# Cross-attention with residual, layer norm and a ternary-weight routed feed-forward network

A Trainium2 kernel in raw Bass, and a series of changes to it. Each change is traced through the code, then its result is given.

The loop `slots` runs b from -1 to 16, and each slot holds 16 units that overlap three stages: the front (projections and weight quantisation) of batch b+1, the attention of batch b and the tail (output projection, layer norm, router, shared feed-forward) of batch b-1. In each unit PE computes scores into `S`, transposes probabilities into `PT` and weighs values into `O`, all in two banks each, while front jobs share the bank `FB` and tail jobs share `TBK`. ACT computes the Exp and most high parts, DVE the maxima, most low parts and statistics, Pool the powers and some elementwise work, and SP the loads and the stacking of `q_st` and `k_st`. Only counting semaphores such as `f_full`, `f_hi`, `t_full` and `pt_lo_ready` order the engines against each other, with wait values computed from g, f and t. After the slots, tokens are gathered from `rows`, passed through their experts and scattered to `out`.

## The inputs

The reference program's inputs, by name, type and shape:

~~~text
x: float32 [16, 256, 256]
ctx_1024: float32 [16, 256, 256]
L0_xattn_Wq1: float32 [256, 512]
L0_xattn_Wk1: float32 [256, 512]
L0_xattn_Wv1: float32 [256, 512]
L0_xattn_Wk2: float32 [256, 512]
L0_xattn_Wv2: float32 [256, 512]
L0_xattn_Wo: float32 [512, 256]
L0_xattn_bo: float32 [256]
L0_ffn_shared_w1: float32 [512, 256]
L0_ffn_shared_w2: float32 [256, 512]
L0_ffn_expert_w1: float32 [8, 512, 256]
L0_ffn_expert_w2: float32 [8, 256, 512]
L0_ffn_router_w: float32 [8, 256]
L0_ffn_ln_gamma: float32 [256]
L0_ffn_ln_beta: float32 [256]
~~~

## The kernel

This version passes the check below. Parts that the changes do not touch are left out, as marked.

~~~python
from contextlib import ExitStack
import concourse.bass as bass
from concourse import mybir
F32 = mybir.dt.float32
F16 = mybir.dt.float16
F32R = mybir.dt.float32r
I32 = mybir.dt.int32
U32 = mybir.dt.uint32
ALU = mybir.AluOpType
ACT = mybir.ActivationFunctionType
AX = mybir.AxisListType
P = 128
B, T, D = 16, 256, 256
HEADS, DH = 8, 64
INNER = HEADS * DH
KEYS = 2 * T
DC = D // P
IC = INNER // P
TB = T // P
KB = KEYS // P
UNITS = TB * HEADS
VW = DH + 1
E, FW = 8, 512
FC = FW // P
EPS = 1e-5
QSCALE = DH ** -0.5
HSCALE = 16.0
RSCALE = 64.0
TILES = B * TB
SLOTS = TILES + E
RING = 4
ABSENT = 8192
FC_CTX, V2, V3, FC_X, Q0, Q1, K0, K1, K2, K3, V0, V1, QUANT = range(13)
FRONT_AT = {0: FC_CTX, 2: V2, 3: V3, 4: FC_X, 5: Q0, 6: Q1, 7: K0, 8: K1, 9: K2, 10: K3, 11: V0, 12: V1, 15: QUANT}
FRONT = 13
SPLIT = 12
OT0, WO0, OT1, WO1, HT, ROUTER, UP0, UP1, DOWN = range(9)
TAIL_AT = {1: OT0, 3: WO0, 4: OT1, 6: WO1, 9: HT, 10: ROUTER, 11: UP0, 12: UP1, 15: DOWN}
TAIL = 9
SHARED_Q = 2
PREP = 3
def xattn_ffn(nc, x, ctx_in, wq1, wk1, wv1, wk2, wv2, wo, bo, sw1, sw2, ew1, ew2, router_w, gamma, beta, out):
    rows = nc.dram_tensor("rows", [B * T, 2 * D], F32, kind="Internal").ap()
    with ExitStack() as ctx:
        def sb(name, shape, dt):
            return ctx.enter_context(nc.sbuf_tensor(name, shape, dt))
        def bank(name):
            return ctx.enter_context(nc.psum_tensor(name, [P, 512], F32))
        def sem(name):
            return ctx.enter_context(nc.semaphore(name))
# ... lines 51 to 115 left out
        S = [bank("S0"), bank("S1")]
        PT = [bank("PT0"), bank("PT1")]
        O = [bank("O0"), bank("O1")]
        FB = bank("FB")
        TBK = bank("TBK")
# ... lines 121 to 211 left out
        def at_least(eng, s, value):
            if isinstance(value, int) and value <= 0:
                return
            eng.wait_ge(s, value)
        def slots(eng, body):
            for b in range(-1, 2):
                body(b, b % 2, (b + 1) // 2)
            with eng.Fori(1, B // 2 - 1) as i:
                body(i * 2, 0, i)
                body(i * 2 + 1, 1, i + 1)
            for b in range(B - 2, B + 1):
                body(b, b % 2, (b + 1) // 2)
        def is_static(b):
            return isinstance(b, int)
        def has_front(b):
            return not is_static(b) or b + 1 < B
        def has_attention(b):
            return not is_static(b) or 0 <= b < B
        def has_tail(b):
            return not is_static(b) or b >= 1
        def units_of(b):
            return range(UNITS)
# ... lines 234 to 321 left out
            def body(b, par, e):
                f, t, fp = b + 1, b - 1, 1 - par
                if has_front(b):
                    at_least(sp, tern_ready, f + SHARED_Q)
                    src = (ew1_v if fp == 0 else ew2_v)[bass.ds(e, 1)].rearrange("e p c d -> p (e c) d")
                    sp.dma_start(raw_up if fp == 0 else raw_down, src).then_inc(raw_loaded, 16)
                    if not is_static(b) or f + 1 < B:
                        nb = bass.ds(f + 1, 1)
                        sp.wait_ge(f_full, f * FRONT + SHARED_Q + FC_CTX + 1)
                        sp.dma_start(c_in[:, :, :], c_v[nb].rearrange("b p t d -> p (b t) d")).then_inc(c_loaded, 16)
                        sp.wait_ge(x1_ready, f + 1)
                        sp.dma_start(x_in[:, :, :], x_v[nb].rearrange("b p t d -> p (b t) d")).then_inc(x_loaded, 16)
                    for s in range(2):
                        sp.wait_ge(f_lo, f * SPLIT + Q0 + s + 1)
                        for odd in range(2):
                            for half in range(2):
                                sp.dma_start(q_st[fp][half * DH:(half + 1) * DH, 4 * s + odd:4 * s + odd + 3:2, :, :],
                                             q_stage[s][odd * DH:(odd + 1) * DH, :, :, :]).then_inc(q_stacked[s], 16)
                    for c in range(IC):
                        sp.wait_ge(f_lo, f * SPLIT + K0 + c + 1)
                        for odd in range(2):
                            for half in range(2):
                                sp.dma_start(k_st[fp][half * DH:(half + 1) * DH, 2 * c + odd, :],
                                             k_stage[c % 2][odd * DH:(odd + 1) * DH, half, :])\
                                    .then_inc(k_stacked[c % 2], 16)
                if has_tail(b):
                    if not is_static(b) or t + 1 < B:
                        sp.wait_ge(x2_ready, t * 2 + 2)
                        sp.dma_start(xb[:, :, :], x_v[bass.ds(t + 1, 1)].rearrange("b p t d -> p (b t) d"))\
                            .then_inc(xr_loaded, 16)
                    sp.wait_ge(r_ready, t + 1)
                    sp.dma_start(rows_v[bass.ds(t, 1)].rearrange("b p t d -> p (b t) d"), row[:, :, :])\
                        .then_inc(rows_stored, 16)
            slots(sp, body)
        @block.gpsimd
        def _(pool):
# ... lines 358 to 373 left out
            def body(b, par, e):
                f, t = b + 1, b - 1
                if has_front(b):
                    pool.wait_ge(ve1_ready, f + 1)
                    g.tensor_tensor(rs1[:, :], ve1[:, :], minus_half[:, :], ALU.pow).then_inc(rs1_ready, 1)
                if has_tail(b):
                    pool.wait_ge(xr_loaded, (t + 1) * 16)
                    if is_static(b) and b == 1:
                        pool.wait_ge(prep_free, PREP)
                    g.tensor_tensor(xb[:, :, :], xb[:, :, :], bo_row[:, :].unsqueeze(1).broadcast_to([P, TB, D]),
                                    ALU.add).then_inc(xb_ready, 1)
                    pool.wait_ge(ve2_ready, t + 1)
                    g.tensor_tensor(rs2[:, :], ve2[:, :], minus_half[:, :], ALU.pow).then_inc(rs2_ready, 1)
                    pool.wait_ge(h_hi_ready, t + 1)
                    g.tensor_tensor(ht_lo[:, :, :], ht[:, :, :], ht_hi[:, :, :], ALU.subtract).then_inc(h_lo_ready, 1)
                    for j in range(2):
                        pool.wait_ge(gate_ready, t * 2 + j + 1)
                        sc = up_scale[:, E, 2 * j:2 * j + 2].unsqueeze(2).broadcast_to([P, 2, T])
                        g.tensor_tensor(gate[j][:, :, :], gate[j][:, :, :], sc, ALU.mult).then_inc(gated, 1)
                        pool.wait_ge(g_hi_ready, t * 2 + j + 1)
                        g.tensor_tensor(g_lo[:, 2 * j:2 * j + 2, :], gate[j][:, :, :], g_hi[:, 2 * j:2 * j + 2, :],
                                        ALU.subtract).then_inc(g_lo_ready, 1)
                    pool.wait_ge(shared_ready, t + 1)
                    g.tensor_tensor(row[:, :, 0:D], row[:, :, 0:D], x2[:, :, :], ALU.add).then_inc(r_ready, 1)
            slots(pool, body)
            pool.wait_ge(rows_stored, 16 * B)
            g.iota(iota_lane, [[1, P]], base=0, channel_multiplier=0,
                   allow_small_or_imprecise_dtypes=True).then_inc(iota_ready, 1)
            g.iota(iota_tile, [[1, SLOTS]], base=0, channel_multiplier=0,
                   allow_small_or_imprecise_dtypes=True).then_inc(iota_ready, 1)
            g.iota(iota_tiles128, [[P, TILES]], base=0, channel_multiplier=0,
                   allow_small_or_imprecise_dtypes=True).then_inc(iota_ready, 1)
            g.iota(iota_tile1, [[1, TILES]], base=1, channel_multiplier=0,
                   allow_small_or_imprecise_dtypes=True).then_inc(iota_ready, 1)
            g.iota(iota_down, [[-1, E]], base=E, channel_multiplier=0,
                   allow_small_or_imprecise_dtypes=True).then_inc(iota_ready, 1)
            g.iota(iota_p, [[1, 1]], base=0, channel_multiplier=1,
                   allow_small_or_imprecise_dtypes=True).then_inc(iota_ready, 1)
            g.memset(ones32, 1.0).then_inc(iota_ready, 1)
            g.memset(row[:, :, :], 0.0).then_inc(zeroed, 1)
            pool.wait_ge(zeroed, 1)
            pool.wait_ge(table_ready, 1)
            def gather(a):
                if a >= RING:
                    pool.wait_ge(e_out, a - RING + 1)
                g.indirect_dma_start(out=g_rows[a % RING], out_offset=None, in_=rows,
                                     in_offset=bass.IndirectOffsetOnAxis(ap=slot_idx[:, a:a + 1], axis=0),
                                     bounds_check=B * T - 1, oob_is_err=False).then_inc(gathered[a % RING], 16)
            for a in range(RING):
                gather(a)
            for a in range(SLOTS):
                pool.wait_ge(e_y, a + 1)
                if a >= 2:
                    pool.wait_ge(stored[a % 2], 16 * (a // 2))
                g.tensor_tensor(e_res[a % 2], e_yv[a % 2], g_rows[a % RING][:, 0:D], ALU.add).then_inc(e_out, 1)
                pool.wait_ge(e_out, a + 1)
                g.indirect_dma_start(out=out, out_offset=bass.IndirectOffsetOnAxis(ap=slot_idx[:, a:a + 1], axis=0),
                                     in_=e_res[a % 2], in_offset=None,
                                     bounds_check=B * T - 1, oob_is_err=False).then_inc(stored[a % 2], 16)
                if a + RING < SLOTS:
                    gather(a + RING)
# ... lines 435 to 437 left out
        def _(act):
            a_ = nc.scalar.activation
            for n in range(5):
                act.wait_ge(weights_in, 16 * 6)
                a_(w_hi[:, n, :, :], landing[n].rearrange("p (c n) -> p c n", c=DC), ACT.Copy,
                   scale=QSCALE if n == WQ else 1.0).then_inc(w_hi_ready, 1)
            a_(wo_hi[:, :, :], landing[5].rearrange("p (c n) -> p c n", c=IC), ACT.Copy).then_inc(w_hi_ready, 1)
            def ternary_move(n, e, down):
                act.wait_ge(f_full, n[0])
                if down:
                    dst = down16[:, bass.ds(e, 1), :, :].rearrange("p a c d -> p (a c d)")
                else:
                    dst = up16[:, bass.ds(e, 1), :, :].rearrange("p a c f -> p (a c f)")
                a_(dst, fb16, ACT.Copy).then_inc(tern_moved, 1)
            ternary_move((1,), E, False)
            act.wait_ge(prep_full, 1)
            tbr = TBK[:, 0:DC * E].rearrange("p (c e) -> p c e", c=DC)
            a_(rw_hi[:, :, :], tbr, ACT.Copy, scale=RSCALE).then_inc(rw_hi_ready, 1)
            ternary_move((2,), E, True)
            act.wait_ge(prep_full, 2)
            a_(bo_row[:, :], TBK[:, 0:D], ACT.Copy).then_inc(prep_free, 1)
            act.wait_ge(prep_full, 3)
            a_(shared_row[:, :], TBK[:, 0:D], ACT.Copy).then_inc(prep_free, 1)
            act.wait_ge(gb_in, 32)
            act.wait_ge(half_up_ready, 1)
            def front_hi(b, par, e, j):
                f, fp = b + 1, 1 - par
                if j == QUANT:
                    ternary_move((f * FRONT + SHARED_Q + QUANT + 1,),
                                 e, fp == 1)
                    return
                act.wait_ge(f_full, f * FRONT + SHARED_Q + j + 1)
                if j in (FC_CTX, FC_X):
                    lo = T if j == FC_CTX else 0
                    a_(xt_hi[:, :, lo:lo + T], fb2, ACT.Copy).then_inc(f_hi, 1)
                elif j in (V0, V1, V2, V3):
                    jb = {V0: 0, V1: 1, V2: 2, V3: 3}[j]
                    a_(v_st[fp][:, 0, jb, :, 0:DH], fb_heads, ACT.Copy).then_inc(f_hi, 1)
                elif j in (Q0, Q1):
                    at_least(act, q_stacked[j - Q0], f * 64)
                    a_(q_stage[j - Q0][:, :, 0, :], fb2, ACT.Copy).then_inc(f_hi, 1)
                else:
                    c = j - K0
                    at_least(act, k_stacked[c % 2], f * 128 + 64 * (c // 2))
                    a_(k_stage[c % 2][:, 0, :], FB[:, :], ACT.Copy).then_inc(f_hi, 1)
            def tail_act(b, j):
                t = b - 1
                if j in (OT0, OT1):
                    act.wait_ge(t_full, t * TAIL + j + 1)
                    a_(ot_hi[:, :, :], TBK[:, :].rearrange("p (c t) -> p c t", c=IC), ACT.Copy)\
                        .then_inc(ot_hi_ready, 1)
                elif j == HT:
                    act.wait_ge(t_full, t * TAIL + j + 1)
                    for c in range(DC):
                        last = a_(ht[:, c, :], tb2[:, c, :], ACT.Identity, bias=gb[:, 1, c:c + 1], scale=gb[:, 0, c:c + 1])
                    last.then_inc(ht_ready, 1)
                    act.wait_ge(ht_ready, t + 1)
                    a_(ht_hi[:, :, :], ht[:, :, :], ACT.Copy).then_inc(h_hi_ready, 1)
                elif j == ROUTER:
                    act.wait_ge(t_full, t * TAIL + j + 1)
                    a_(logits[:, bass.ds(t * TB, TB), :], TBK[:, 0:TB * E].rearrange("p (t e) -> p t e", e=E),
                       ACT.Copy).then_inc(logits_ready, 1)
                elif j in (UP0, UP1):
                    act.wait_ge(t_full, t * TAIL + j + 1)
                    for c in range(2):
                        n = 2 * (j - UP0) + c
                        last = a_(th[:, c, :], tb2[:, c, :], ACT.Tanh, scale=half_up[:, n:n + 1])
                    last.then_inc(th_ready, 1)
            def body(b, par, e):
                for u in units_of(b):
                    g = b * UNITS + u
                    if has_attention(b):
                        act.wait_ge(max_ready, g + 1)
                        if not (is_static(b) and b == 0 and u < 2):
                            act.wait_ge(pt_ready, g - 1)
                        a_(probs[u % 2][:, :], S[u % 2][:, :], ACT.Exp, bias=neg_max[:, u % 4:u % 4 + 1])\
                            .then_inc(probs_ready, 1)
                    if (has_attention(b) and not (is_static(b) and b == 0 and u == 0)) or (is_static(b) and b == B and u == 0):
                        act.wait_ge(pt_ready, g)
                        if not (is_static(b) and b == 0 and u < 3):
                            act.wait_ge(pv_done, g - 2)
                        a_(pt_hi[(u + 1) % 2][:, :, :], PT[(u + 1) % 2][:, :].rearrange("p (k i) -> p k i", k=KB),
                           ACT.Copy).then_inc(pt_hi_ready, 1)
                    if has_front(b) and u in FRONT_AT:
                        front_hi(b, par, e, FRONT_AT[u])
                    if has_tail(b) and u in TAIL_AT:
                        tail_act(b, TAIL_AT[u])
            slots(act, body)
            act.wait_ge(dve_step, 2)
            a_(exps, exps, ACT.Exp, scale=1.0 / RSCALE).then_inc(exps_ready, 1)
            for n in range(4):
                act.wait_ge(rowscale_full, n + 1)
                a_(row_scales[:, 2 * n:2 * n + 2, :], FB[:, :].rearrange("p (e d) -> p e d", e=2), ACT.Copy)\
                    .then_inc(rowscale_free, 1)
            def split_ht(a, s):
                act.wait_ge(e_ht_full, a + 1)
# ... lines 534 to 540 left out
                if not (is_static(a) and a < 2):
                    act.wait_ge(e_up_full, a - 1)
                a_(e_hth[s], e_htf[s], ACT.Copy).then_inc(e_ht_hi, 1)
            def tanh_and_hi(a, s):
                act.wait_ge(e_u, a + 1)
                a_(e_tanh[s], e_up[s], ACT.Tanh, scale=1.0 / HSCALE).then_inc(e_th, 1)
                act.wait_ge(e_g, a + 1)
                if not (is_static(a) and a < 2):
                    act.wait_ge(e_down_full, a - 1)
                a_(e_gh[s], e_gate[s], ACT.Copy).then_inc(e_g_hi, 1)
            split_ht(0, 0)
            split_ht(1, 1)
# ... lines 553 to 564 left out
        def _(dve):
            v = nc.vector
            for n in range(5):
                dve.wait_ge(w_hi_ready, n + 1)
                v.scalar_tensor_tensor(w_lo[:, n, :, :].rearrange("p c n -> p (c n)"), landing[n],
                                       QSCALE if n == WQ else 1.0,
                                       w_hi[:, n, :, :].rearrange("p c n -> p (c n)").bitcast(F32),
                                       ALU.mult, ALU.subtract).then_inc(w_lo_ready, 1)
            dve.wait_ge(w_hi_ready, 6)
            v.tensor_tensor(wo_lo[:, :, :], landing[5].rearrange("p (c n) -> p c n", c=IC),
                            wo_hi[:, :, :].bitcast(F32), ALU.subtract).then_inc(w_lo_ready, 1)
            def quantise(n, e, down):
                cols, width = (DC, FW) if down else (FC, D)
                raw = raw_down if down else raw_up
                dve.wait_ge(raw_loaded, (n + 1) * 16)
                v.tensor_reduce(w_abs[:, 0:cols], raw, AX.X, ALU.add, apply_absolute_value=True).then_inc(abs_ready, 1)
                dve.wait_ge(abs_ready, n + 1)
                v.tensor_scalar(w_abs[:, 0:cols], w_abs[:, 0:cols], 1.0 / width, EPS, ALU.mult, ALU.max)\
                    .then_inc(scale_ready, 1)
                dve.wait_ge(scale_ready, n + 1)
                v.tensor_scalar(w_half[:, 0, 0:cols], w_abs[:, 0:cols], 0.5, None, ALU.mult).then_inc(half_ready, 1)
                v.tensor_scalar(w_half[:, 1, 0:cols], w_abs[:, 0:cols], -0.5, None, ALU.mult).then_inc(half_ready, 1)
                dst = (down_scale if down else up_scale)[:, bass.ds(e, 1), 0:cols].rearrange("p a c -> p (a c)")
                v.tensor_scalar(dst, w_abs[:, 0:cols], 1.0 / HSCALE if down else HSCALE / 2, None, ALU.mult)\
                    .then_inc(half_ready, 1)
                if is_static(n) and n == 0:
                    v.tensor_scalar(half_up[:, :], w_abs[:, :], 0.5, None, ALU.mult).then_inc(half_up_ready, 1)
                dve.wait_ge(half_ready, n * 3 + 3)
                at_least(dve, f_full, quant_job(n - 1))
                bc = [w_half[:, i, 0:cols].unsqueeze(2).broadcast_to([P, cols, 1024 // cols]) for i in range(2)]
                v.tensor_tensor(above[:, :].rearrange("p (c d) -> p c d", c=cols), raw, bc[0], ALU.is_gt)\
                    .then_inc(sign_ready, 1)
                v.tensor_tensor(under[:, :].rearrange("p (c d) -> p c d", c=cols), raw, bc[1], ALU.is_lt)\
                    .then_inc(sign_ready, 1)
                dve.wait_ge(sign_ready, n * 2 + 2)
                v.tensor_tensor(above[:, :], above[:, :], under[:, :], ALU.subtract).then_inc(tern_ready, 1)
            def quant_job(n):
                if is_static(n) and n < SHARED_Q:
                    return n + 1
                return (n - SHARED_Q) * FRONT + SHARED_Q + QUANT + 1
            quantise(0, E, False)
            dve.wait_ge(rw_hi_ready, 1)
            v.scalar_tensor_tensor(rw_lo[:, :, :].rearrange("p c e -> p (c e)"), TBK[:, 0:DC * E], RSCALE,
                                   rw_hi[:, :, :].rearrange("p c e -> p (c e)"), ALU.mult, ALU.subtract)\
                .then_inc(prep_free, 1)
            quantise(1, E, True)
            dve.wait_ge(half_ready, 6)
            for c in range(DC):
                v.tensor_scalar(diag[:, c, :], ident[:, :], down_scale[:, E, c:c + 1], None, ALU.mult)\
                    .then_inc(diag_ready, 1)
            def settle(s, value):
                dve.wait_ge(s, value)
                v.memset(pause[:, :], 0.0)
            def layernorm_front(b):
                f = b + 1
                dve.wait_ge(x_loaded, (f + 1) * 16)
                for i in range(TB):
                    v.bn_stats(st1[:, i, :], x_in[:, i, :]).then_inc(stats1, 1)
                settle(stats1, f * 2 + 2)
                for i in range(TB):
                    v.bn_aggr(mv1[:, i, :], st1[:, i, :]).then_inc(var1, 1)
                dve.wait_ge(var1, f * 2 + 2)
                v.tensor_scalar(ve1[:, :], mv1[:, :, 1], EPS, None, ALU.add).then_inc(ve1_ready, 1)
            def normalise_front(b):
                f = b + 1
                dve.wait_ge(rs1_ready, f + 1)
                for i in range(TB):
                    last = v.tensor_scalar(x1[:, i, :], x_in[:, i, :], mv1[:, i, 0:1], rs1[:, i:i + 1],
                                           ALU.subtract, ALU.mult)
                last.then_inc(x1_ready, 1)
            def front_lo(b, par, j):
                f, fp = b + 1, 1 - par
                if j == QUANT:
                    return
                n = j
                dve.wait_ge(f_hi, f * SPLIT + n + 1)
                if j in (FC_CTX, FC_X):
                    lo = T if j == FC_CTX else 0
                    v.tensor_tensor(xt_lo[:, :, lo:lo + T], fb2, xt_hi[:, :, lo:lo + T].bitcast(F32), ALU.subtract)\
                        .then_inc(f_lo, 1)
                elif j in (V0, V1, V2, V3):
                    jb = {V0: 0, V1: 1, V2: 2, V3: 3}[j]
                    v.tensor_tensor(v_st[fp][:, 1, jb, :, 0:DH], fb_heads, v_st[fp][:, 0, jb, :, 0:DH], ALU.subtract)\
                        .then_inc(f_lo, 1)
                elif j in (Q0, Q1):
                    s = j - Q0
                    v.tensor_tensor(q_stage[s][:, :, 1, :], fb2, q_stage[s][:, :, 0, :], ALU.subtract).then_inc(f_lo, 1)
                else:
                    s = (j - K0) % 2
                    v.tensor_tensor(k_stage[s][:, 1, :], FB[:, :], k_stage[s][:, 0, :], ALU.subtract).then_inc(f_lo, 1)
            def normalise_heads(n, k):
                o4 = O[k % 2][:, 0:4 * VW].rearrange("p (h d) -> p h d", h=4)
                dve.wait_ge(pv_done, (n + 1) * 4)
                v.reciprocal(inv_sum[:, :], o4[:, :, DH]).then_inc(inv_ready, 1)
                dve.wait_ge(inv_ready, n + 1)
                dst = o_sb[:, k // 2, (k % 2) * 4 * DH:(k % 2 + 1) * 4 * DH].rearrange("p (h d) -> p h d", h=4)
                v.tensor_tensor(dst, o4[:, :, 0:DH], inv_sum[:, :].unsqueeze(2).broadcast_to([P, 4, DH]), ALU.mult)\
                    .then_inc(normed, 1)
            def tail_dve(b, j):
                t = b - 1
                if j in (OT0, OT1):
                    dve.wait_ge(ot_hi_ready, t * 2 + (j == OT1) + 1)
                    v.tensor_tensor(ot_lo[:, :, :], TBK[:, :].rearrange("p (c t) -> p c t", c=IC),
                                    ot_hi[:, :, :].bitcast(F32), ALU.subtract).then_inc(ot_lo_ready, 1)
                elif j in (WO0, WO1):
                    i = int(j == WO1)
                    dve.wait_ge(t_full, t * TAIL + j + 1)
                    if i == 0:
                        dve.wait_ge(xb_ready, t + 1)
                        at_least(dve, r_ready, t)
                    v.tensor_tensor(x2[:, i, :], TBK[:, 0:D], xb[:, i, :], ALU.add).then_inc(x2_ready, 1)
                    dve.wait_ge(x2_ready, t * 2 + i + 1)
                    v.bn_stats(st2[:, i, :], x2[:, i, :]).then_inc(stats2, 1)
                    settle(stats2, t * 2 + i + 1)
                    v.bn_aggr(mv2[:, i, :], st2[:, i, :]).then_inc(var2, 1)
                    if i == TB - 1:
                        dve.wait_ge(var2, t * 2 + 2)
                        v.tensor_scalar(ve2[:, :], mv2[:, :, 1], 1.0 + EPS, EPS * EPS, ALU.mult, ALU.add)\
                            .then_inc(ve2_ready, 1)
                elif j in (UP0, UP1):
                    n = j - UP0
                    dve.wait_ge(th_ready, t * 2 + n + 1)
                    v.scalar_tensor_tensor(gate[n][:, :, :].rearrange("p c t -> p (c t)"),
                                           th[:, :, :].rearrange("p c t -> p (c t)"), 1.0, TBK[:, :],
                                           ALU.add, ALU.mult).then_inc(gate_ready, 1)
                elif j == DOWN:
                    dve.wait_ge(t_full, t * TAIL + j + 1)
                    v.tensor_tensor(row[:, :, 0:D], tb2, shared_row[:, :].unsqueeze(1).broadcast_to([P, TB, D]),
                                    ALU.mult).then_inc(shared_ready, 1)
            def layernorm_tail(b):
                t = b - 1
                dve.wait_ge(rs2_ready, t + 1)
                at_least(dve, rows_stored, t * 16)
                for i in range(TB):
                    last = v.tensor_scalar(row[:, i, D:2 * D], x2[:, i, :], mv2[:, i, 0:1], rs2[:, i:i + 1],
                                           ALU.subtract, ALU.mult)
                last.then_inc(hn_ready, 1)
            def gate_hi(b, n):
                t = b - 1
                dve.wait_ge(gated, t * 2 + n + 1)
                v.tensor_copy(g_hi[:, 2 * n:2 * n + 2, :], gate[n][:, :, :]).then_inc(g_hi_ready, 1)
            def body(b, par, e):
                for u in units_of(b):
                    g = b * UNITS + u
                    if has_attention(b):
                        dve.wait_ge(scores_ready, g + 1)
                        v.tensor_reduce(neg_max[:, u % 4:u % 4 + 1], S[u % 2][:, :], AX.X, ALU.max, negate=True)\
                            .then_inc(max_ready, 1)
                    if (has_attention(b) and not (is_static(b) and b == 0 and u == 0)) or (is_static(b) and b == B and u == 0):
                        s = (u + 1) % 2
                        dve.wait_ge(pt_hi_ready, g)
                        v.tensor_tensor(pt_lo[s][:, :, :], PT[s][:, :].rearrange("p (k i) -> p k i", k=KB),
                                        pt_hi[s][:, :, :], ALU.subtract).then_inc(pt_lo_ready, 1)
                    if u % 4 == 1 and ((has_attention(b) and not (is_static(b) and b == 0 and u == 1)) or
                                       (is_static(b) and b == B and u == 1)):
                        normalise_heads(b * 4 + u // 4 - 1, (u // 4 - 1) % 4)
                    if has_front(b):
                        if u == 0:
                            layernorm_front(b)
                        if u == 2:
                            normalise_front(b)
                        if u in FRONT_AT:
                            front_lo(b, par, FRONT_AT[u])
                        if u == 13:
                            quantise(b + 1 + SHARED_Q, e, par == 0)
                    if has_tail(b):
                        if u in TAIL_AT:
                            tail_dve(b, TAIL_AT[u])
                        if u == 8:
                            layernorm_tail(b)
                        if u == 12:
                            gate_hi(b, 0)
                        if u == 13:
                            gate_hi(b, 1)
            slots(dve, body)
            step = [0]
            def then(ins):
                step[0] += 1
                ins.then_inc(dve_step, 1)
                dve.wait_ge(dve_step, step[0])
            def spread(ap, shape, axis):
                return ap.unsqueeze(axis).broadcast_to(shape)
            TE = [P, TILES, E]
# ... lines 748 to 756 left out
            v.tensor_tensor(diag_all.rearrange("p (n k) -> p n k", k=P), spread(ident[:, :], [P, E * DC, P], 1),
                            spread(down_scale[:, 0:E, :].rearrange("p e c -> p (e c)"), [P, E * DC, P], 2),
                            ALU.mult).then_inc(dmat_ready, 1)
            dve.wait_ge(exps_ready, 1)
            then(v.tensor_reduce(esum, exps, AX.X, ALU.add))
# ... lines 762 to 786 left out
            TL, TA = [P, TILES, P], [P, TILES, SLOTS]
            then(v.tensor_tensor(lane_hot, spread(iota_lane, TL, 1), spread(lane, TL, 2), ALU.is_equal))
            then(v.tensor_tensor(tile_hot, spread(iota_tile, TA, 1), spread(slot_tile, TA, 2), ALU.is_equal))
            v.tensor_tensor(map_ids[:, :, 0, :], tile_hot, spread(iota_tile1, TA, 2), ALU.mult).then_inc(maps_ready, 1)
            v.tensor_scalar(map_ids[:, :, 1, :], tile_hot, iota_p, None, ALU.mult).then_inc(maps_ready, 1)
            v.tensor_tensor(map_probs[:, :, 0, :], tile_hot, spread(p_hi, TA, 2), ALU.mult).then_inc(maps_ready, 1)
            v.tensor_tensor(map_probs[:, :, 1, :], tile_hot, spread(p_lo, TA, 2), ALU.mult).then_inc(maps_ready, 1)
            EA = [P, SLOTS, E]
            owner = gate[0][:, :, :].rearrange("p c t -> p (c t)")[:, 0:SLOTS * E].rearrange("p (a e) -> p a e", e=E)
# ... lines 796 to 810 left out
            def split_lo(a, s):
                dve.wait_ge(e_ht_hi, a + 1)
                v.tensor_tensor(e_htl[s], e_htf[s], e_hth[s], ALU.subtract).then_inc(e_ht_lo, 1)
            def gate_up(a, s):
                e = dve.value_load(tile_ei[0:1, bass.ds(a, 1)], min_val=0, max_val=E - 1)
                dve.wait_ge(e_up_full, a + 1)
                sc = up_scale[:, bass.ds(e, 1), :].rearrange("p a c -> p (a c)")
                v.tensor_tensor(e_up[s].rearrange("p (c t) -> p c t", c=FC),
                                PT[s][:, :].rearrange("p (c t) -> p c t", c=FC),
                                spread(sc, [P, FC, P], 2), ALU.mult).then_inc(e_u, 1)
                return e
            def gate_out(a, s):
                dve.wait_ge(e_th, a + 1)
                v.scalar_tensor_tensor(e_gate[s], e_tanh[s], 1.0, e_up[s], ALU.add, ALU.mult).then_inc(e_g, 1)
                dve.wait_ge(e_g_hi, a + 1)
                v.tensor_tensor(e_gl[s], e_gate[s], e_gh[s], ALU.subtract).then_inc(e_g_lo, 1)
            def scale_out(a, s):
                e = dve.value_load(tile_ei[0:1, bass.ds(a, 1)], min_val=0, max_val=E - 1)
# ... lines 829 to 831 left out
                v.scalar_tensor_tensor(e_yv[s], O[s][:, 0:D], slot_prob[:, bass.ds(a, 1)],
                                       row_scales[:, bass.ds(e, 1), :].rearrange("p a d -> p (a d)"),
                                       ALU.mult, ALU.mult).then_inc(e_y, 1)
            def round_(a):
                split_lo(a, 1)
# ... lines 837 to 858 left out
        def _(pe):
# ... lines 860 to 876 left out
            pe.wait_ge(prep_free, 1)
            mm(TBK[:, 0:D], ones[0:1, :], small[0:1, :], start=True, stop=True).then_inc(prep_full, 1)
            pe.wait_ge(diag_ready, DC)
            pe.wait_ge(prep_free, 2)
            mm(TBK[:, 0:D], ones[:, :], diag[:, :, :], start=True, stop=True).then_inc(prep_full, 1)
            pe.wait_ge(prep_free, PREP)
            pe.wait_ge(w_lo_ready, 6)
            def front_job(b, par, j):
                f, fp = b + 1, 1 - par
                if j == FC_CTX:
                    pe.wait_ge(tern_moved, f + SHARED_Q)
                    pe.wait_ge(c_loaded, (f + 1) * 16)
                else:
# ... lines 890 to 912 left out
                else:
                    cols = slice((j - K0) * P, (j - K0 + 1) * P)
                    for k, w in enumerate((WK1, WK2)):
                        last = split_product(fb2[:, k, :], [(w_hi[:, w, c, cols], w_lo[:, w, c, cols],
                                                             xt_hi[:, c, k * T:(k + 1) * T], xt_lo[:, c, k * T:(k + 1) * T])
                                                            for c in range(DC)])
                last.then_inc(f_full, 1)
            def scores(b, par, u):
                g = b * UNITS + u
                ib, h = u // HEADS, u % HEADS
                if u == 0:
                    for s in range(2):
                        pe.wait_ge(q_stacked[s], (b + 1) * 64)
                        pe.wait_ge(k_stacked[s], (b + 1) * 128)
                if not (is_static(b) and b == 0 and u < 2):
                    pe.wait_ge(probs_ready, g - 1)
                for k in range(2):
                    last = mm(S[u % 2][:, :], q_st[par][:, h, k, ib * P:(ib + 1) * P], k_st[par][:, h, :],
                              start=(k == 0), stop=(k == 1))
                last.then_inc(scores_ready, 1)
            def transpose_probs(g, s, ring):
                pe.wait_ge(probs_ready, g + 1)
                if ring:
                    pe.wait_ge(pt_lo_ready, g - 1)
                for k in range(KB):
                    last = nc.tensor.transpose(PT[s][:, k * P:(k + 1) * P], probs[s][:, k * P:(k + 1) * P], ident[:, :])
                last.then_inc(pt_ready, 1)
            def weigh_values(g, u, par, group, ring):
                h, k = u % HEADS, u // 4
                if u % 4 == 0 and ring:
                    pe.wait_ge(normed, group - 1)
                pe.wait_ge(pt_lo_ready, g + 1)
                o1 = O[k % 2][:, (u % 4) * VW:(u % 4 + 1) * VW]
                for jb in range(KB):
                    mm(o1, pt_hi[u % 2][:, jb, :], v_st[par][:, 0, jb, h, :], start=(jb == 0), stop=False)
                    mm(o1, pt_hi[u % 2][:, jb, :], v_st[par][:, 1, jb, h, :], start=False, stop=False)
                    last = mm(o1, pt_lo[u % 2][:, jb, :], v_st[par][:, 0, jb, h, :], start=False, stop=(jb == KB - 1))
                last.then_inc(pv_done, 1)
            def tail_job(b, j):
                t = b - 1
                read, count = {OT0: (shared_ready, t), WO0: (ot_lo_ready, t * 2 + 1), OT1: (x2_ready, t * 2 + 1),
                               WO1: (ot_lo_ready, t * 2 + 2), HT: (x2_ready, t * 2 + 2), ROUTER: (ht_ready, t + 1),
                               UP0: (logits_ready, t + 1), UP1: (gate_ready, t * 2 + 1),
                               DOWN: (gate_ready, t * 2 + 2)}[j]
                at_least(pe, read, count)
                if j in (OT0, OT1):
                    i = int(j == OT1)
                    pe.wait_ge(normed, t * 4 + 2 * i + 2)
                    for c in range(IC):
                        last = nc.tensor.transpose(TBK[:, c * P:(c + 1) * P], o_sb[:, i, c * P:(c + 1) * P], ident[:, :])
                elif j in (WO0, WO1):
                    last = split_product(TBK[:, 0:D], [(ot_hi[:, c, :], ot_lo[:, c, :], wo_hi[:, c, :], wo_lo[:, c, :])
                                                       for c in range(IC)])
                elif j == HT:
                    pe.wait_ge(hn_ready, t + 1)
                    for i in range(TB):
                        for c in range(DC):
                            last = nc.tensor.transpose(tb2[:, c, i * P:(i + 1) * P], row[:, i, D + c * P:D + (c + 1) * P],
                                                       ident[:, :])
                elif j == ROUTER:
                    pe.wait_ge(h_lo_ready, t + 1)
                    for i in range(TB):
                        tok = slice(i * P, (i + 1) * P)
                        last = split_product(TBK[:, i * E:(i + 1) * E],
                                             [(ht_hi[:, c, tok], ht_lo[:, c, tok], rw_hi[:, c, :], rw_lo[:, c, :])
                                              for c in range(DC)])
                elif j in (UP0, UP1):
                    for k in range(2):
                        n = 2 * (j - UP0) + k
                        for c in range(DC):
                            w = up16[:, E, c, n * P:(n + 1) * P]
                            mm(tb2[:, k, :], w, ht_hi[:, c, :], start=(c == 0), stop=False)
                            last = mm(tb2[:, k, :], w, ht_lo[:, c, :], start=False, stop=(c == DC - 1))
                else:
                    pe.wait_ge(g_lo_ready, t * 2 + 2)
                    for i in range(TB):
                        tok = slice(i * P, (i + 1) * P)
                        for c in range(FC):
                            mm(tb2[:, i, :], g_hi[:, c, tok], down16[:, E, c, :], start=(c == 0), stop=False)
                            last = mm(tb2[:, i, :], g_lo[:, c, tok], down16[:, E, c, :], start=False, stop=(c == FC - 1))
                last.then_inc(t_full, 1)
            def body(b, par, e):
                last_slot = is_static(b) and b == B
                for u in units_of(b):
                    g = b * UNITS + u
                    if has_attention(b):
                        scores(b, par, u)
                    if has_front(b) and u in FRONT_AT:
                        front_job(b, par, FRONT_AT[u])
                    if (has_attention(b) and not (is_static(b) and b == 0 and u == 0)) or (last_slot and u == 0):
                        transpose_probs(g - 1, (u + 1) % 2, not (is_static(b) and g - 1 < 2))
                    if has_tail(b) and u in TAIL_AT:
                        tail_job(b, TAIL_AT[u])
                    if (has_attention(b) and not (is_static(b) and b == 0 and u < 2)) or (last_slot and u < 2):
                        pu = (u - 2) % UNITS
                        pp = par if u >= 2 else 1 - par
                        weigh_values(g - 2, pu, pp, b * 4 + (u - 2) // 4, not (is_static(b) and g - 2 < 8))
            slots(pe, body)
            pe.wait_ge(onehot_ready, 1)
            mm(S[0][:, 0:TILES * E], below16[:, :], hot16, start=True, stop=True)
            mm(S[1][:, 0:TILES * E], ones16[:, :], hot16, start=True, stop=True).then_inc(ranks_ready, 1)
            pe.wait_ge(dmat_ready, 1)
            for n in range(4):
                at_least(pe, rowscale_free, n)
                mm(FB[:, :], ones[:, :], diag_all[:, n * 512:(n + 1) * 512], start=True, stop=True)\
                    .then_inc(rowscale_full, 1)
            pe.wait_ge(maps_ready, 4)
# ... lines 1020 to 1033 left out
            def up(a, s):
# ... lines 1035 to 1044 left out
                last.then_inc(e_up_full, 1)
            def down(a, s):
                e = pe.value_load(tile_ei[0:1, bass.ds(a, 1)], min_val=0, max_val=E - 1)
                pe.wait_ge(e_g_lo, a + 1)
# ... lines 1049 to 1072 left out
_INS = ["x", "ctx_1024", "L0_xattn_Wq1", "L0_xattn_Wk1", "L0_xattn_Wv1", "L0_xattn_Wk2", "L0_xattn_Wv2",
        "L0_xattn_Wo", "L0_xattn_bo", "L0_ffn_shared_w1", "L0_ffn_shared_w2", "L0_ffn_expert_w1",
        "L0_ffn_expert_w2", "L0_ffn_router_w", "L0_ffn_ln_gamma", "L0_ffn_ln_beta"]
def kernel(**inputs):
# ... lines 1077 to 1081 left out
    for name in _INS:
        a = np.ascontiguousarray(inputs[name])
        arrays[f"in_{name}"] = a
        args.append(nc.dram_tensor(f"in_{name}", a.shape, mybir.dt.from_np(a.dtype), kind="ExternalInput").ap())
    out = nc.dram_tensor("out", [B * T, D], F32, kind="ExternalOutput").ap()
# ... lines 1087 to 1090 left out
~~~

## The check

Each version is built for the chip and then run in the instruction-level simulator with its race detector on. The run must end, and the outputs must be finite and agree with the reference within bounds. A version can fail by a data race (a PSUM bank conflict among them), a semaphore race, a deadlock, NaN or inf, wrong values, a read of memory that it has not written, or a refusal by the build. The simulator fills memory that was never written with NaN and refuses most reads of bytes that still belong to an earlier tile.

## Change 1, to the kernel above

~~~diff
--- before.py
+++ after.py
@@ -31,11 +31,12 @@
 RING = 4
 ABSENT = 8192
 FC_CTX, V2, V3, FC_X, Q0, Q1, K0, K1, K2, K3, V0, V1, QUANT = range(13)
-FRONT_AT = {0: FC_CTX, 2: V2, 3: V3, 4: FC_X, 5: Q0, 6: Q1, 7: K0, 8: K1, 9: K2, 10: K3, 11: V0, 12: V1, 15: QUANT}
+FRONT_AT = {0: FC_CTX, 2: V2, 3: V3, 4: FC_X, 5: Q0, 6: Q1, 7: K0, 8: K1, 9: K2, 10: K3, 11: V0, 12: V1, 14: QUANT}
+QUANTISE_AT = {6: 0, 8: 1, 11: 2, 13: 3}
 FRONT = 13
 SPLIT = 12
 OT0, WO0, OT1, WO1, HT, ROUTER, UP0, UP1, DOWN = range(9)
-TAIL_AT = {1: OT0, 3: WO0, 4: OT1, 6: WO1, 9: HT, 10: ROUTER, 11: UP0, 12: UP1, 15: DOWN}
+TAIL_AT = {0: OT0, 1: WO0, 2: OT1, 3: WO1, 6: HT, 8: ROUTER, 9: UP0, 10: UP1, 14: DOWN}
 TAIL = 9
 SHARED_Q = 2
 PREP = 3
@@ -573,9 +574,23 @@
             dve.wait_ge(w_hi_ready, 6)
             v.tensor_tensor(wo_lo[:, :, :], landing[5].rearrange("p (c n) -> p c n", c=IC),
                             wo_hi[:, :, :].bitcast(F32), ALU.subtract).then_inc(w_lo_ready, 1)
-            def quantise(n, e, down):
+            def quantise(n, e, down, stage):
                 cols, width = (DC, FW) if down else (FC, D)
                 raw = raw_down if down else raw_up
+                if stage == 0:
+                    row_scale(n, e, cols, width, raw, down)
+                    return
+                if stage == 1:
+                    dve.wait_ge(half_ready, n * 3 + 3)
+                    at_least(dve, f_full, quant_job(n - 1))
+                if stage < 3:
+                    side = w_half[:, stage - 1, 0:cols].unsqueeze(2).broadcast_to([P, cols, 1024 // cols])
+                    dst = (above, under)[stage - 1][:, :].rearrange("p (c d) -> p c d", c=cols)
+                    v.tensor_tensor(dst, raw, side, ALU.is_gt if stage == 1 else ALU.is_lt).then_inc(sign_ready, 1)
+                    return
+                dve.wait_ge(sign_ready, n * 2 + 2)
+                v.tensor_tensor(above[:, :], above[:, :], under[:, :], ALU.subtract).then_inc(tern_ready, 1)
+            def row_scale(n, e, cols, width, raw, down):
                 dve.wait_ge(raw_loaded, (n + 1) * 16)
                 v.tensor_reduce(w_abs[:, 0:cols], raw, AX.X, ALU.add, apply_absolute_value=True).then_inc(abs_ready, 1)
                 dve.wait_ge(abs_ready, n + 1)
@@ -589,25 +604,18 @@
                     .then_inc(half_ready, 1)
                 if is_static(n) and n == 0:
                     v.tensor_scalar(half_up[:, :], w_abs[:, :], 0.5, None, ALU.mult).then_inc(half_up_ready, 1)
-                dve.wait_ge(half_ready, n * 3 + 3)
-                at_least(dve, f_full, quant_job(n - 1))
-                bc = [w_half[:, i, 0:cols].unsqueeze(2).broadcast_to([P, cols, 1024 // cols]) for i in range(2)]
-                v.tensor_tensor(above[:, :].rearrange("p (c d) -> p c d", c=cols), raw, bc[0], ALU.is_gt)\
-                    .then_inc(sign_ready, 1)
-                v.tensor_tensor(under[:, :].rearrange("p (c d) -> p c d", c=cols), raw, bc[1], ALU.is_lt)\
-                    .then_inc(sign_ready, 1)
-                dve.wait_ge(sign_ready, n * 2 + 2)
-                v.tensor_tensor(above[:, :], above[:, :], under[:, :], ALU.subtract).then_inc(tern_ready, 1)
             def quant_job(n):
                 if is_static(n) and n < SHARED_Q:
                     return n + 1
                 return (n - SHARED_Q) * FRONT + SHARED_Q + QUANT + 1
-            quantise(0, E, False)
+            for stage in range(4):
+                quantise(0, E, False, stage)
             dve.wait_ge(rw_hi_ready, 1)
             v.scalar_tensor_tensor(rw_lo[:, :, :].rearrange("p c e -> p (c e)"), TBK[:, 0:DC * E], RSCALE,
                                    rw_hi[:, :, :].rearrange("p c e -> p (c e)"), ALU.mult, ALU.subtract)\
                 .then_inc(prep_free, 1)
-            quantise(1, E, True)
+            for stage in range(4):
+                quantise(1, E, True, stage)
             dve.wait_ge(half_ready, 6)
             for c in range(DC):
                 v.tensor_scalar(diag[:, c, :], ident[:, :], down_scale[:, E, c:c + 1], None, ALU.mult)\
@@ -710,6 +718,8 @@
                         dve.wait_ge(scores_ready, g + 1)
                         v.tensor_reduce(neg_max[:, u % 4:u % 4 + 1], S[u % 2][:, :], AX.X, ALU.max, negate=True)\
                             .then_inc(max_ready, 1)
+                    if has_front(b) and u - 1 in FRONT_AT:
+                        front_lo(b, par, FRONT_AT[u - 1])
                     if (has_attention(b) and not (is_static(b) and b == 0 and u == 0)) or (is_static(b) and b == B and u == 0):
                         s = (u + 1) % 2
                         dve.wait_ge(pt_hi_ready, g)
@@ -723,14 +733,12 @@
                             layernorm_front(b)
                         if u == 2:
                             normalise_front(b)
-                        if u in FRONT_AT:
-                            front_lo(b, par, FRONT_AT[u])
-                        if u == 13:
-                            quantise(b + 1 + SHARED_Q, e, par == 0)
+                        if u in QUANTISE_AT:
+                            quantise(b + 1 + SHARED_Q, e, par == 0, QUANTISE_AT[u])
                     if has_tail(b):
-                        if u in TAIL_AT:
-                            tail_dve(b, TAIL_AT[u])
-                        if u == 8:
+                        if u - 1 in TAIL_AT:
+                            tail_dve(b, TAIL_AT[u - 1])
+                        if u == 5:
                             layernorm_tail(b)
                         if u == 12:
                             gate_hi(b, 0)
@@ -997,16 +1005,16 @@
                     g = b * UNITS + u
                     if has_attention(b):
                         scores(b, par, u)
-                    if has_front(b) and u in FRONT_AT:
-                        front_job(b, par, FRONT_AT[u])
                     if (has_attention(b) and not (is_static(b) and b == 0 and u == 0)) or (last_slot and u == 0):
                         transpose_probs(g - 1, (u + 1) % 2, not (is_static(b) and g - 1 < 2))
-                    if has_tail(b) and u in TAIL_AT:
-                        tail_job(b, TAIL_AT[u])
                     if (has_attention(b) and not (is_static(b) and b == 0 and u < 2)) or (last_slot and u < 2):
                         pu = (u - 2) % UNITS
                         pp = par if u >= 2 else 1 - par
                         weigh_values(g - 2, pu, pp, b * 4 + (u - 2) // 4, not (is_static(b) and g - 2 < 8))
+                    if has_tail(b) and u in TAIL_AT:
+                        tail_job(b, TAIL_AT[u])
+                    if has_front(b) and u in FRONT_AT:
+                        front_job(b, par, FRONT_AT[u])
             slots(pe, body)
             pe.wait_ge(onehot_ready, 1)
             mm(S[0][:, 0:TILES * E], below16[:, :], hot16, start=True, stop=True)
~~~

The change splits `quantise` into four stages at units 6, 8, 11 and 13, retimes `TAIL_AT` and `QUANT`, moves DVE's `front_lo` and `tail_dve` one unit later, and puts PE's tail and front jobs last in each unit. Two things are to be checked: whether `raw`, `w_half`, `above` and `under` stay intact between stages, and whether the new order leaves no cycle of waits among PE, ACT and DVE.

Stage 0 waits for `raw_loaded` at (n+1)*16, and SP issues that load behind `at_least(sp, tern_ready, f + SHARED_Q)`. With n = f+2 this asks for n finished quantisations, so stage 3 of n-1, which itself waited for both compares, is complete before `w_half` or `under` is rewritten. The next load asks for n+1, so `raw` holds through unit 11. Stage 1 waits for `half_ready` n*3+3 and for `f_full` at the previous QUANT job before it rewrites `above`. All four buffers hold.

In unit u PE runs `scores`, the transpose of g-1 and the weighing of g-2 before its jobs. These need `probs_ready` g and `pt_lo_ready` g-1, raised in unit u-1, and `normed` and the stacking counts from earlier units. ACT's Exp and `pt_hi` copy, ahead of `front_hi`, need only those steps and DVE's `max_ready`. The rest of DVE's unit needs `front_hi` and `tail_act` of u-1. PE's jobs come after all of it: WO0 at unit 1 waits for `ot_lo_ready` from DVE's unit 1, HT at 6 for `hn_ready` from unit 5. Keys end at 14, so `u - 1` covers each, and every wait points backwards.

Verdict: it passes the check.

Result: the version passed the check.

## Change 2, on top of change 1

~~~diff
--- before.py
+++ after.py
@@ -507,22 +507,22 @@
             def body(b, par, e):
                 for u in units_of(b):
                     g = b * UNITS + u
+                    if has_front(b) and u - 1 in FRONT_AT:
+                        front_hi(b, par, e, FRONT_AT[u - 1])
+                    if (has_attention(b) and not (is_static(b) and b == 0 and u == 0)) or (is_static(b) and b == B and u == 0):
+                        act.wait_ge(pt_ready, g)
+                        if not (is_static(b) and b == 0 and u < 3):
+                            act.wait_ge(pv_done, g - 2)
+                        a_(pt_hi[(u + 1) % 2][:, :, :], PT[(u + 1) % 2][:, :].rearrange("p (k i) -> p k i", k=KB),
+                           ACT.Copy).then_inc(pt_hi_ready, 1)
                     if has_attention(b):
                         act.wait_ge(max_ready, g + 1)
                         if not (is_static(b) and b == 0 and u < 2):
                             act.wait_ge(pt_ready, g - 1)
                         a_(probs[u % 2][:, :], S[u % 2][:, :], ACT.Exp, bias=neg_max[:, u % 4:u % 4 + 1])\
                             .then_inc(probs_ready, 1)
-                    if (has_attention(b) and not (is_static(b) and b == 0 and u == 0)) or (is_static(b) and b == B and u == 0):
-                        act.wait_ge(pt_ready, g)
-                        if not (is_static(b) and b == 0 and u < 3):
-                            act.wait_ge(pv_done, g - 2)
-                        a_(pt_hi[(u + 1) % 2][:, :, :], PT[(u + 1) % 2][:, :].rearrange("p (k i) -> p k i", k=KB),
-                           ACT.Copy).then_inc(pt_hi_ready, 1)
-                    if has_front(b) and u in FRONT_AT:
-                        front_hi(b, par, e, FRONT_AT[u])
-                    if has_tail(b) and u in TAIL_AT:
-                        tail_act(b, TAIL_AT[u])
+                    if has_tail(b) and u - 1 in TAIL_AT:
+                        tail_act(b, TAIL_AT[u - 1])
             slots(act, body)
             act.wait_ge(dve_step, 2)
             a_(exps, exps, ACT.Exp, scale=1.0 / RSCALE).then_inc(exps_ready, 1)
~~~

The change reorders the scalar engine's unit so that the previous unit's `front_hi` comes first, then the `pt_hi` copy, the Exp, and the previous unit's `tail_act`. Two things are to be checked: whether each `tail_act` can finish before the `tail_dve` and `tail_job` that wait on it without a cycle, and whether the `pt_ready` and `pv_done` waits ahead of the Exp never depend on that Exp.

`tail_act` for key u-1 waits for `t_full` from PE's unit u-1. The Exp ahead of it needs `max_ready` g+1, DVE's first instruction of unit u, fed by `scores`, PE's first step of unit u. On DVE, `tail_dve` for key u-1 stands behind `front_lo`, answered by ACT's first step, and `pt_lo`, answered by ACT's second. PE's `tail_job` of unit u follows its three attention steps. So ROUTER at key 8 raises `logits_ready` in ACT's unit 9, and UP0 waits for it after the attention steps of PE's unit 9. QUANT at key 14 is moved in unit 15. These waits form no cycle.

The `pt_hi` copy waits for `pt_ready` g, whose last transpose is that of g-1 and waits for `probs_ready` g, the Exp of g-1. Ahead of it on PE, `scores` waits for `probs_ready` g-1. The wait for `pv_done` g-2 needs the weighing of g-3, hence `pt_lo_ready` g-2 from DVE's unit g-2. At g = 0 the guard skips the copy, so Exp 0 starts the chain. Neither wait reaches the Exp of unit g.

Verdict: it passes the check.

Result: the version passed the check.

## Change 3, to the kernel above

~~~diff
--- before.py
+++ after.py
@@ -506,22 +506,22 @@
             def body(b, par, e):
                 for u in units_of(b):
                     g = b * UNITS + u
+                    if has_front(b) and u - 1 in FRONT_AT:
+                        front_hi(b, par, e, FRONT_AT[u - 1])
+                    if (has_attention(b) and not (is_static(b) and b == 0 and u == 0)) or (is_static(b) and b == B and u == 0):
+                        act.wait_ge(pt_ready, g)
+                        if not (is_static(b) and b == 0 and u < 3):
+                            act.wait_ge(pv_done, g - 2)
+                        a_(pt_hi[(u + 1) % 2][:, :, :], PT[(u + 1) % 2][:, :].rearrange("p (k i) -> p k i", k=KB),
+                           ACT.Copy).then_inc(pt_hi_ready, 1)
                     if has_attention(b):
                         act.wait_ge(max_ready, g + 1)
                         if not (is_static(b) and b == 0 and u < 2):
                             act.wait_ge(pt_ready, g - 1)
                         a_(probs[u % 2][:, :], S[u % 2][:, :], ACT.Exp, bias=neg_max[:, u % 4:u % 4 + 1])\
                             .then_inc(probs_ready, 1)
-                    if (has_attention(b) and not (is_static(b) and b == 0 and u == 0)) or (is_static(b) and b == B and u == 0):
-                        act.wait_ge(pt_ready, g)
-                        if not (is_static(b) and b == 0 and u < 3):
-                            act.wait_ge(pv_done, g - 2)
-                        a_(pt_hi[(u + 1) % 2][:, :, :], PT[(u + 1) % 2][:, :].rearrange("p (k i) -> p k i", k=KB),
-                           ACT.Copy).then_inc(pt_hi_ready, 1)
-                    if has_front(b) and u in FRONT_AT:
-                        front_hi(b, par, e, FRONT_AT[u])
-                    if has_tail(b) and u in TAIL_AT:
-                        tail_act(b, TAIL_AT[u])
+                    if has_tail(b) and u - 1 in TAIL_AT:
+                        tail_act(b, TAIL_AT[u - 1])
             slots(act, body)
             act.wait_ge(dve_step, 2)
             a_(exps, exps, ACT.Exp, scale=1.0 / RSCALE).then_inc(exps_ready, 1)
~~~

The change makes the scalar engine run `front_hi` and `tail_act` for the previous unit, and places the `pt_hi` copy before the Exp, leaving the other engines' schedules alone. Two things are to be checked: whether every `FRONT_AT` entry, `QUANT` included, is still reached within the 16 units, and whether `tail_act` can run before DVE's same-numbered `tail_dve` needs it, given the Exp's wait on `max_ready`.

`FRONT_AT` ends with `15: QUANT` and the units run from 0 to 15. ACT now tests `u - 1 in FRONT_AT`, so key 15 would need u = 16 and the `ternary_move` in `front_hi` is never issued. The two setup moves leave `tern_moved` at 2. In slot -1, f = 0 and `pe.wait_ge(tern_moved, f + SHARED_Q)` asks for 2. In slot 0, f = 1 and it asks for 3, so PE stops at FC_CTX with `f_full` at 2 + 13 = 15. ACT reaches unit 1 and waits there for `f_full` 13+2+0+1 = 16. DVE, in unit 0, waits for `f_hi` 13, which ACT raises after that wait. The missing move belonged to slot -1, which ACT has left, so the three stay parked.

DVE's `tail_dve` for OT0 stands in unit 1 and waits for `ot_hi_ready`. ACT reaches that `tail_act` in unit 2, behind an Exp that waits for DVE's unit 2 maximum. This is a second circle, but `has_tail` begins at slot 1, so slot 0 stops first.

Verdict: it deadlocks.

Result: the version deadlocked.

~~~text
DeadlockException: Deadlock detected!
simulate(): machine quiescent with 22 timeline(s) still parked — deadlock:
  core 0 I-1063: parked on SemWait { wait: SyncWait { sync_type: semaphore, id: 118, ant_name: Some("f_full"), wait_mode: sem_ge_imm, wait_value: Some(16), wait_reg: None }, receive_overhead_ns: 8 }
  core 0 I-1065: parked on DeviceAcquire { device: Engine { engine: Activation, component: WAIT_STAGE }, role: OTHER, parts: DeviceParts { mask: 65535, mode: 0 } }
  core 0 I-1067: parked on DeviceAcquire { device: Engine { engine: Activation, component: WAIT_STAGE }, role: OTHER, parts: DeviceParts { mask: 65535, mode: 0 } }
  core 0 I-1069: parked on DeviceAcquire { device: Engine { engine: Activation, component: WAIT_STAGE }, role: OTHER, parts: DeviceParts { mask: 65535, mode: 0 } }
[cut]
~~~

## Change 4, on top of change 2

~~~diff
--- before.py
+++ after.py
@@ -36,7 +36,7 @@
 FRONT = 13
 SPLIT = 12
 OT0, WO0, OT1, WO1, HT, ROUTER, UP0, UP1, DOWN = range(9)
-TAIL_AT = {0: OT0, 1: WO0, 2: OT1, 3: WO1, 6: HT, 8: ROUTER, 9: UP0, 10: UP1, 14: DOWN}
+TAIL_AT = {0: OT0, 1: WO0, 3: OT1, 4: WO1, 7: HT, 9: ROUTER, 10: UP0, 11: UP1, 14: DOWN}
 TAIL = 9
 SHARED_Q = 2
 PREP = 3
@@ -509,6 +509,8 @@
                     g = b * UNITS + u
                     if has_front(b) and u - 1 in FRONT_AT:
                         front_hi(b, par, e, FRONT_AT[u - 1])
+                    if has_tail(b) and u - 1 in TAIL_AT:
+                        tail_act(b, TAIL_AT[u - 1])
                     if (has_attention(b) and not (is_static(b) and b == 0 and u == 0)) or (is_static(b) and b == B and u == 0):
                         act.wait_ge(pt_ready, g)
                         if not (is_static(b) and b == 0 and u < 3):
@@ -521,8 +523,6 @@
                             act.wait_ge(pt_ready, g - 1)
                         a_(probs[u % 2][:, :], S[u % 2][:, :], ACT.Exp, bias=neg_max[:, u % 4:u % 4 + 1])\
                             .then_inc(probs_ready, 1)
-                    if has_tail(b) and u - 1 in TAIL_AT:
-                        tail_act(b, TAIL_AT[u - 1])
             slots(act, body)
             act.wait_ge(dve_step, 2)
             a_(exps, exps, ACT.Exp, scale=1.0 / RSCALE).then_inc(exps_ready, 1)
@@ -623,11 +623,13 @@
             def settle(s, value):
                 dve.wait_ge(s, value)
                 v.memset(pause[:, :], 0.0)
-            def layernorm_front(b):
+            def stats_front(b):
                 f = b + 1
                 dve.wait_ge(x_loaded, (f + 1) * 16)
                 for i in range(TB):
                     v.bn_stats(st1[:, i, :], x_in[:, i, :]).then_inc(stats1, 1)
+            def variance_front(b):
+                f = b + 1
                 settle(stats1, f * 2 + 2)
                 for i in range(TB):
                     v.bn_aggr(mv1[:, i, :], st1[:, i, :]).then_inc(var1, 1)
@@ -681,14 +683,6 @@
                         dve.wait_ge(xb_ready, t + 1)
                         at_least(dve, r_ready, t)
                     v.tensor_tensor(x2[:, i, :], TBK[:, 0:D], xb[:, i, :], ALU.add).then_inc(x2_ready, 1)
-                    dve.wait_ge(x2_ready, t * 2 + i + 1)
-                    v.bn_stats(st2[:, i, :], x2[:, i, :]).then_inc(stats2, 1)
-                    settle(stats2, t * 2 + i + 1)
-                    v.bn_aggr(mv2[:, i, :], st2[:, i, :]).then_inc(var2, 1)
-                    if i == TB - 1:
-                        dve.wait_ge(var2, t * 2 + 2)
-                        v.tensor_scalar(ve2[:, :], mv2[:, :, 1], 1.0 + EPS, EPS * EPS, ALU.mult, ALU.add)\
-                            .then_inc(ve2_ready, 1)
                 elif j in (UP0, UP1):
                     n = j - UP0
                     dve.wait_ge(th_ready, t * 2 + n + 1)
@@ -699,6 +693,18 @@
                     dve.wait_ge(t_full, t * TAIL + j + 1)
                     v.tensor_tensor(row[:, :, 0:D], tb2, shared_row[:, :].unsqueeze(1).broadcast_to([P, TB, D]),
                                     ALU.mult).then_inc(shared_ready, 1)
+            def residual_stats(b, j):
+                t = b - 1
+                if j in (WO0, WO1):
+                    i = int(j == WO1)
+                    dve.wait_ge(x2_ready, t * 2 + i + 1)
+                    v.bn_stats(st2[:, i, :], x2[:, i, :]).then_inc(stats2, 1)
+                    settle(stats2, t * 2 + i + 1)
+                    v.bn_aggr(mv2[:, i, :], st2[:, i, :]).then_inc(var2, 1)
+                    if i == TB - 1:
+                        dve.wait_ge(var2, t * 2 + 2)
+                        v.tensor_scalar(ve2[:, :], mv2[:, :, 1], 1.0 + EPS, EPS * EPS, ALU.mult, ALU.add)\
+                            .then_inc(ve2_ready, 1)
             def layernorm_tail(b):
                 t = b - 1
                 dve.wait_ge(rs2_ready, t + 1)
@@ -720,6 +726,8 @@
                             .then_inc(max_ready, 1)
                     if has_front(b) and u - 1 in FRONT_AT:
                         front_lo(b, par, FRONT_AT[u - 1])
+                    if has_tail(b) and u - 1 in TAIL_AT:
+                        tail_dve(b, TAIL_AT[u - 1])
                     if (has_attention(b) and not (is_static(b) and b == 0 and u == 0)) or (is_static(b) and b == B and u == 0):
                         s = (u + 1) % 2
                         dve.wait_ge(pt_hi_ready, g)
@@ -730,15 +738,17 @@
                         normalise_heads(b * 4 + u // 4 - 1, (u // 4 - 1) % 4)
                     if has_front(b):
                         if u == 0:
-                            layernorm_front(b)
-                        if u == 2:
+                            stats_front(b)
+                        if u == 1:
+                            variance_front(b)
+                        if u == 3:
                             normalise_front(b)
                         if u in QUANTISE_AT:
                             quantise(b + 1 + SHARED_Q, e, par == 0, QUANTISE_AT[u])
                     if has_tail(b):
                         if u - 1 in TAIL_AT:
-                            tail_dve(b, TAIL_AT[u - 1])
-                        if u == 5:
+                            residual_stats(b, TAIL_AT[u - 1])
+                        if u == 7:
                             layernorm_tail(b)
                         if u == 12:
                             gate_hi(b, 0)
@@ -1003,14 +1013,16 @@
                 last_slot = is_static(b) and b == B
                 for u in units_of(b):
                     g = b * UNITS + u
-                    if has_attention(b):
-                        scores(b, par, u)
                     if (has_attention(b) and not (is_static(b) and b == 0 and u == 0)) or (last_slot and u == 0):
                         transpose_probs(g - 1, (u + 1) % 2, not (is_static(b) and g - 1 < 2))
                     if (has_attention(b) and not (is_static(b) and b == 0 and u < 2)) or (last_slot and u < 2):
                         pu = (u - 2) % UNITS
                         pp = par if u >= 2 else 1 - par
                         weigh_values(g - 2, pu, pp, b * 4 + (u - 2) // 4, not (is_static(b) and g - 2 < 8))
+                    if u + 1 < UNITS and has_attention(b):
+                        scores(b, par, u + 1)
+                    elif u + 1 == UNITS and (not is_static(b) or b + 1 < B):
+                        scores(b + 1, 1 - par, 0)
                     if has_tail(b) and u in TAIL_AT:
                         tail_job(b, TAIL_AT[u])
                     if has_front(b) and u in FRONT_AT:
~~~

The change issues `scores` one unit ahead, across slot boundaries too, retimes `TAIL_AT`, splits DVE's layer-norm statistics, and moves `tail_act` and `tail_dve` ahead of `pt_hi` and `pt_lo`. Two things are to be checked: whether early `scores` finds its `S` bank drained and `q_st` and `k_st` stacked, and whether the tail chain through `TBK`, `x2_ready` and `hn_ready` closes no cycle of waits.

`scores` for unit g waits for `probs_ready` g-1, the Exp of g-2, the last to read that `S[u % 2]`; that Exp itself waited for DVE's maximum. PE issues this in unit g-1, and the Exp lies in ACT's unit g-2. At unit 15 the call `scores(b + 1, 1 - par, 0)` waits for `q_stacked` (b+2)*64 and `k_stacked` (b+2)*128. In slot b SP stacks f = b+1, adding 4*16 = 64 and 2*4*16 = 128. Its last `f_lo`, for K3 at key 10, comes in DVE's unit 11. The bank is drained and both operands are stacked.

`tail_act` for key u-1 needs from other engines only `t_full` of PE's unit u-1, and `tail_dve` follows it in DVE's unit u. WO0 gives `x2_ready` 2t+1 in unit 2, and OT1 asks for it at 3. WO1 at 4 gives 2t+2 and `ve2_ready` in unit 5. Pool's `rs2_ready` then serves `layernorm_tail` in unit 7, and HT, after the attention steps of PE's unit 7, takes `hn_ready`. `xb_ready` follows `variance_front` in unit 1. DOWN at 14 reaches DVE in unit 15. Each wait looks back.

Verdict: it passes the check.

Result: the version passed the check.
